# Decoder layer with self-attention, rotary cross-attention and mixture of experts

A Trainium2 kernel in raw Bass, and a series of changes to it. Each change is traced through the code, then its result is given.

The kernel has three builders: self-attention over pairs of batch items, cross-attention over 32 items against 1500 context positions, and routed experts. In cross-attention every engine runs `period(n, u, it)` as a software pipeline: keys of item `n + 2` are projected and rotated, values, row maxima and stacked operands of item `n + 1` are made, item `n` is scored, exponentiated and multiplied with its values, and item `n - 1` gets its last value product, is transposed and normalised. Keys are split into a high part `kh` and a low part `kl`, and the sync engine's transfers stack both in `kst`, so that one matmul sums the products and a row carrying minus the maximum. Double buffers are indexed by the parity of the item, and PSUM banks such as `k_bank` are shared between jobs. Semaphores whose counts only rise order the engines, with targets computed from the item number.

## The inputs

The reference program's inputs, by name, type and shape:

~~~text
x: float32 [32, 56, 128]
ctx_1024: float32 [32, 1500, 128]
L0_attn_Wq: float32 [128, 128]
L0_attn_Wk: float32 [128, 128]
L0_attn_Wv: float32 [128, 128]
L0_attn_Wo: float32 [128, 128]
L0_xattn_wq: float32 [128, 128]
L0_xattn_bq: float32 [128]
L0_xattn_wk: float32 [128, 128]
L0_xattn_bk: float32 [128]
L0_xattn_wv: float32 [128, 128]
L0_xattn_bv: float32 [128]
L0_xattn_wo: float32 [128, 128]
L0_xattn_bo: float32 [128]
L0_ffn_w_router: float32 [8, 128]
L0_ffn_w_gate: float32 [256, 128]
L0_ffn_w_down: float32 [8, 128, 256]
~~~

## The kernel

This version passes the check below. Parts that the changes do not touch are left out, as marked.

~~~python
from contextlib import ExitStack
import concourse.bass as bass
from concourse import mybir
F32 = mybir.dt.float32
F32R = mybir.dt.float32r
U32 = mybir.dt.uint32
ALU = mybir.AluOpType
ACT = mybir.ActivationFunctionType
AX = mybir.AxisListType
B, T, D, H, S = 32, 56, 128, 16, 1500
DH = D // H
NT = B // 2
HALF = 64
HT = H * T
KT, NK = 125, 12
NE, FH = 8, 256
CAPACITY = -(-B * T * 5 // (NE * 4))
KC, NKC = 500, 3
NG = HT // 128
HG = 4
VW = DH + 1
EPS = 1e-5
PACK = [("ident", 128), ("causal", T), ("mask_nat", H), ("mask_split", H), ("mask_stack", HG), ("mask_m", NG),
# ... lines 24 to 26 left out
PACK_AT = {}
PACK_N = 0
# ... lines 29 to 31 left out
def wait(eng, sem, value):
    if isinstance(value, int) and value <= 0:
        return
    eng.wait_ge(sem, value)
# ... lines 36 to 49 left out
def build_self_attention(nc, x_dram, pack, xres, qh, q3, fresh):
    with ExitStack() as ctx:
        sb = lambda name, shape, dt=F32: ctx.enter_context(nc.sbuf_tensor(name, shape, dt))
        sem = lambda name: ctx.enter_context(nc.semaphore("a_" + name))
        bank = [ctx.enter_context(nc.psum_tensor(f"a_bank{i}", [128, 512], F32)) for i in range(8)]
# ... lines 55 to 72 left out
        ql = sb("a_ql", [128, B, T])
        names = ("x_in pads ln var_ready std_ready rstd ytile_ready yT_mm yT_copied prj_mm prj_copied kblk_ready s_mm "
                 "masked max_ready shifted exp_done pT_mm pT_copied pv_mm den_ready inv_ready on_ready oT_mm oT_copied "
                 "out_mm x_added y2_ready y2T_mm y2T_copied q_mm q_biased q_rot q_sum q_high q_low q3_in").split()
# ... lines 77 to 79 left out
        FIRST, LAST = -2, NT
        def periods(eng, period):
            period(-2, 2)
            period(-1, 3)
            with eng.Fori(0, 3) as it:
                for u in range(4):
                    period(4 * it + u, u)
            for p in range(12, NT):
                period(p, p % 4)
        def has(p):
            return not isinstance(p, int) or 0 <= p < NT
        @block.sync
        def _(sp):
            xv = x_dram.rearrange("(i two) t d -> two t i d", two=2)
            sp.wait_ge(s["pads"], 1)
            sp.dma_start(xres[0:T, :, :], xv[0]).then_inc(s["x_in"], 16)
            sp.dma_start(xres[HALF:HALF + T, :, :], xv[1]).then_inc(s["x_in"], 16)
            sp.wait_ge(s["q_high"], 1)
            for half in range(2):
                for g in range(4):
                    src = slice(64 * half + 16 * g, 64 * half + 16 * g + 16)
                    for quad in range(2):
                        dst = slice(32 * quad + 16 * half, 32 * quad + 16 * half + 16)
                        sp.dma_start(q3[dst, g, :, :], qh[src, :, :]).then_inc(s["q3_in"], 16)
            sp.wait_ge(s["q_low"], 1)
            for half in range(2):
                for g in range(4):
                    src = slice(64 * half + 16 * g, 64 * half + 16 * g + 16)
                    dst = slice(64 + 16 * half, 80 + 16 * half)
                    sp.dma_start(q3[dst, g, :, :], ql[src, :, :]).then_inc(s["q3_in"], 16)
            sp.wait_ge(s["q3_in"], 16 * 24)
        @block.gpsimd
        def _(pool):
            pool.wait_ge(s["pack_in"], 16)
            def period(p, u):
                q, b = p + 2, u % 2
                if has(q):
                    pool.wait_ge(s["prj_copied"], 3 * q + 1)
                    wait(pool, s["s_mm"], q - 1)
                    for a in range(2):
                        kT = prj[:, (u + 2) % 4, 128 + HALF * a:128 + HALF * a + T]
                        nc.gpsimd.tensor_tensor(kblk[:, b, a, :, :], mid(kT, H), last(w("mask_nat"), T),
                                                ALU.mult).then_inc(s["kblk_ready"], 1)
            periods(pool, period)
        @block.scalar
        def _(act):
            act.wait_ge(s["var_ready"], 1)
            nc.scalar.activation(stats[:, 3, :], stats[:, 2, :], ACT.Sqrt).then_inc(s["std_ready"], 1)
            def period(p, u):
                q, r = p + 2, p + 1
                if has(p):
                    act.wait_ge(s["pT_mm"], p + 1)
                    wait(act, s["pv_mm"], p)
                    for c in range(2):
                        ins = nc.scalar.activation(pT[:, 4 * c:4 * c + 4, :].rearrange("p h t -> p (h t)"),
                                                   bank[4 + c][:, :], ACT.Copy)
                    ins.then_inc(s["pT_copied"], 1)
                if has(q):
                    act.wait_ge(s["yT_mm"], q + 1)
                    wait(act, s["prj_mm"], q - 1)
                    nc.scalar.activation(yT[:, u % 2, :], bank[0][:, 0:128], ACT.Copy).then_inc(s["yT_copied"], 1)
                    act.wait_ge(s["prj_mm"], q + 1)
                    nc.scalar.activation(prj[:, (u + 2) % 4, :], bank[1][:, 0:256], ACT.Copy).then_inc(s["prj_copied"], 1)
                    for odd in range(2):
                        rows = slice(HALF * odd, HALF * odd + T)
                        nc.scalar.activation(
                            vblk[rows, (u + 2) % 4, :, :, odd, :].rearrange("p a j d -> p (a j) d"),
                            bank[1][rows, 256:512].rearrange("p (aj two d) -> p aj two d", two=2, d=DH)[:, :, odd, :],
                            ACT.Copy).then_inc(s["prj_copied"], 1)
                if has(r):
                    act.wait_ge(s["shifted"], r + 1)
                    a = att[:, (u + 1) % 2, :, 0:T]
                    nc.scalar.activation(a, a, ACT.Exp, scale=float(DH) ** -0.5).then_inc(s["exp_done"], 1)
                if has(p):
                    act.wait_ge(s["oT_mm"], p + 1)
                    wait(act, s["out_mm"], p)
                    nc.scalar.activation(oT[:, :], bank[6][:, 128:256], ACT.Copy).then_inc(s["oT_copied"], 1)
            periods(act, period)
            act.wait_ge(s["var_ready"], 2)
            nc.scalar.activation(stats[:, 3, :], stats[:, 2, :], ACT.Sqrt).then_inc(s["std_ready"], 1)
            for c in range(4):
                act.wait_ge(s["y2T_mm"], c + 1)
                nc.scalar.activation(y2T[:, 4 * c:4 * c + 4, :].rearrange("p i t -> p (i t)"), bank[c][:, :],
                                     ACT.Copy).then_inc(s["y2T_copied"], 1)
            for c in range(4):
                act.wait_ge(s["q_mm"], c + 1)
                nc.scalar.activation(qa[:, 8 * c:8 * c + 8, :],
                                     bank[4 + c][:, :].rearrange("p (b t) -> p b t", t=HALF)[:, :, 0:T],
                                     ACT.Identity, bias=w("bq")).then_inc(s["q_biased"], 1)
            act.wait_ge(s["q_sum"], 1)
            nc.scalar.activation(qh[:, :, :].bitcast(F32R), qb[:, :, :], ACT.Copy).then_inc(s["q_high"], 1)
        @block.tensor
        def _(pe):
            pe.wait_ge(s["pack_in"], 16)
            def period(p, u):
# ... lines 175 to 187 left out
                if has(r):
                    pe.wait_ge(s["kblk_ready"], 2 * (r + 1))
                    wait(pe, s["masked"], r)
                    for hh in range(2):
                        for a in range(2):
                            ins = nc.tensor.matmul(
# ... lines 194 to 196 left out
                                start=True, stop=True)
                    ins.then_inc(s["s_mm"], 1)
                if has(q):
                    pe.wait_ge(s["yT_copied"], q + 1)
# ... lines 201 to 237 left out
        def _(dve):
# ... lines 239 to 255 left out
            done = norm(0, False)
            dve.wait_ge(s["pack_in"], 16)
            def period(p, u):
                q, r, b = p + 2, p + 1, u % 2
                if has(q):
                    wait(dve, s["yT_mm"], q - 1)
                    at = bass.ds(q, 1) if not isinstance(q, int) else slice(q, q + 1)
                    nc.vector.tensor_tensor(ytile[:, b, :].unsqueeze(1), xc[:, at, :],
                                            last(stats[:, 5, at], D), ALU.mult).then_inc(s["ytile_ready"], 1)
                if has(p):
                    dve.wait_ge(s["exp_done"], p + 1)
                    nc.vector.tensor_reduce(small[:, 2, :], att[:, b, :, 0:T], AX.X, ALU.add).then_inc(s["den_ready"], 1)
                    dve.wait_ge(s["den_ready"], p + 1)
                    nc.vector.reciprocal(small[:, 3, :], small[:, 2, :]).then_inc(s["inv_ready"], 1)
                if has(r):
                    dve.wait_ge(s["s_mm"], r + 1)
                    wait(dve, s["pT_mm"], r - 1)
                    a = att[:, (u + 1) % 2, :, 0:T]
                    for hh in range(2):
                        ins = nc.vector.tensor_tensor(
                            a[:, 8 * hh:8 * hh + 8, :], bank[2 + hh][:, 0:HT // 2].rearrange("p (h t) -> p h t", t=T),
                            mid(w("causal"), 8), ALU.add)
                    ins.then_inc(s["masked"], 1)
                    dve.wait_ge(s["masked"], r + 1)
                    nc.vector.tensor_reduce(small[:, 0, :], a, AX.X, ALU.max).then_inc(s["max_ready"], 1)
                    dve.wait_ge(s["max_ready"], r + 1)
                    nc.vector.tensor_tensor(a, a, last(small[:, 0, :], T), ALU.subtract).then_inc(s["shifted"], 1)
                if has(p):
                    dve.wait_ge(s["pv_mm"], p + 1)
                    dve.wait_ge(s["inv_ready"], p + 1)
                    wait(dve, s["oT_mm"], p)
                    nc.vector.tensor_tensor(on[:, :].rearrange("p (h d) -> p h d", d=DH),
                                            bank[6][:, 0:128].rearrange("p (h d) -> p h d", d=DH),
                                            last(small[:, 3, :], DH), ALU.mult).then_inc(s["on_ready"], 1)
                    dve.wait_ge(s["out_mm"], p + 1)
                    at = bass.ds(p, 1) if not isinstance(p, int) else slice(p, p + 1)
                    nc.vector.tensor_tensor(xres[:, at, :], xres[:, at, :], bank[7][:, 0:128].unsqueeze(1),
                                            ALU.add).then_inc(s["x_added"], 1)
            periods(dve, period)
            dve.wait_ge(s["x_added"], NT)
            norm(done, True)
            nc.vector.tensor_tensor(xc[:, :, :], xc[:, :, :], last(stats[:, 5, :], D), ALU.mult)\
                .then_inc(s["y2_ready"], 1)
            dve.wait_ge(s["q_biased"], 4)
            sinq, lo, hi = w("sinq"), slice(0, 64), slice(64, 128)
            nc.vector.tensor_tensor(ql[lo, :, :], qa[hi, :, :], mid(sinq[hi], B), ALU.mult)
            nc.vector.tensor_tensor(ql[hi, :, :], qa[lo, :, :], mid(sinq[lo], B), ALU.mult)
            nc.vector.tensor_tensor(qb[:, :, :], qa[:, :, :], mid(w("cosq"), B), ALU.mult).then_inc(s["q_rot"], 1)
            dve.wait_ge(s["q_rot"], 1)
            nc.vector.tensor_tensor(qb[:, :, :], qb[:, :, :], ql[:, :, :], ALU.add).then_inc(s["q_sum"], 1)
            dve.wait_ge(s["q_high"], 1)
            nc.vector.tensor_tensor(ql[:, :, :], qb[:, :, :], qh[:, :, :], ALU.subtract).then_inc(s["q_low"], 1)
def build_cross_attention(nc, ctxT, rot, pack, qh, q3, oall):
    with ExitStack() as ctx:
        sb = lambda name, shape, dt=F32: ctx.enter_context(nc.sbuf_tensor(name, shape, dt))
        sem = lambda name: ctx.enter_context(nc.semaphore("b_" + name))
        psum = lambda name, shape: ctx.enter_context(nc.psum_tensor("b_" + name, shape, F32))
        w = lambda name: pack[:, PACK_AT[name][0]:PACK_AT[name][1]]
        ident = w("ident")
        max_bank = psum("max_bank", [128, 2, 512])
        exp_bank = psum("exp_bank", [128, 3, 512])
        o_bank = psum("o_bank", [128, 2, 2 * T])
        v_bank = psum("v_bank", [128, 512])
        k_bank = psum("k_bank", [128, 512])
        cosk = sb("b_cosk", [128, S])
        sink = sb("b_sink", [128, S])
        cx = sb("b_cx", [128, 2, S])
        kb = sb("b_kb", [128, S])
        kr = sb("b_kr", [128, S])
        ks = sb("b_ks", [128, S])
        kh = sb("b_kh", [128, 2, S], F32R)
        kl = sb("b_kl", [128, S], F32R)
        kst = sb("b_kst", [128, 2, 4, S], F32R)
        v = sb("b_v", [KT, 2, NK, H, VW])
        prob = sb("b_prob", [KT, 3, HT])
        qblk = sb("b_qblk", [128, 2, HT], F32R)
        qst = sb("b_qst", [128, 2, HT], F32R)
        part = sb("b_part", [128, NG, NKC])
        mx = sb("b_mx", [128, NG])
        osb = sb("b_osb", [128, 2, 2, HALF])
        inv = sb("b_inv", [128, 2, 4, 1])
        names = ("ctx_in0 ctx_in1 rot_in kst_in0 kst_in1 ones_ready k_mm k_copied v_mm v_copied cos_done sin_done k_sum "
                 "kh_done kl_done qblk_ready qst_ready maxs_mm chunk_max max_ready mT_mm row_ready s_mm exp_done pv_mm "
                 "o_copied oT_mm inv_ready o_ready").split()
        s = {name: sem(name) for name in names}
        kst_in, ctx_in = [s["kst_in0"], s["kst_in1"]], [s["ctx_in0"], s["ctx_in1"]]
        KDMA = 16 * 24
        NS, NM = 2 * NK, NG * NKC
        block = ctx.enter_context(nc.Block())
        def periods(eng, period):
            for n in range(-2, 2):
                period(n, n % 2, n // 2)
            with eng.Fori(1, B // 2 - 1) as it:
                for u in range(2):
                    period(2 * it + u, u, it)
            for n in range(B - 2, B + 1):
                period(n, n % 2, n // 2)
        def has(n):
            return not isinstance(n, int) or 0 <= n < B
        def row(n):
            return bass.ds(n, 1) if not isinstance(n, int) else slice(n, n + 1)
        @block.sync
        def _(sp):
            sp.dma_start(cx[:, 0, :], ctxT[0]).then_inc(ctx_in[0], 16)
            sp.dma_start(cx[:, 1, :], ctxT[1]).then_inc(ctx_in[1], 16)
            sp.dma_start(cosk[:, :], rot[0]).then_inc(s["rot_in"], 16)
            sp.dma_start(sink[:, :], rot[1]).then_inc(s["rot_in"], 16)
            def period(n, u, it):
                m, o = n + 1, 1 - u
                if has(n + 3):
                    nxt = ctxT[n + 3] if isinstance(n, int) else \
                        ctxT[bass.ds(sp.snap(n + 3), 1)].rearrange("o p s -> (o p) s")
                made, used = m + 1, 3 * (m + 1)
                if not isinstance(n, int):
                    made, used = sp.snap(made), sp.snap(used)
                if has(m):
                    sp.wait_ge(s["kh_done"], made)
                    for part_, dsts in (("h", (0, 64)), ("l", (32,))):
                        if part_ == "l":
                            sp.wait_ge(s["kl_done"], made)
                        src = kh[:, o, :] if part_ == "h" else kl
                        for half in range(2):
                            for g in range(4):
                                at = slice(64 * half + 16 * g, 64 * half + 16 * g + 16)
                                for d in dsts:
                                    sp.dma_start(kst[d + 16 * half:d + 16 * half + 16, o, g, :].bitcast(F32),
                                                 src[at, :].bitcast(F32)).then_inc(kst_in[o], 16)
                if has(n + 3) and (not isinstance(n, int) or n >= -1):
                    sp.wait_ge(s["v_mm"], used)
                    sp.wait_ge(s["k_mm"], used)
                    sp.dma_start(cx[:, o, :], nxt).then_inc(ctx_in[o], 16)
            for n in range(-2, 2):
                period(n, n % 2, n // 2)
            with sp.Fori(1, B // 2 - 2) as it:
                for u in range(2):
                    period(2 * it + u, u, it)
            for n in range(B - 4, B):
                period(n, n % 2, n // 2)
        @block.gpsimd
        def _(pool):
            nc.gpsimd.memset(kst[96:128, :, :, :].bitcast(F32), 1.0).then_inc(s["ones_ready"], 1)
            pool.wait_ge(s["ones_ready"], 2)
            pool.wait_ge(s["rot_in"], 32)
            def block_queries(n, b):
                wait(pool, s["maxs_mm"], NM * (n - 1))
                nc.gpsimd.tensor_tensor(qblk[:, b, :].rearrange("p (h t) -> p h t", t=T),
                                        qh[:, row(n), :].broadcast_to([128, H, T]),
                                        last(w("mask_split"), T), ALU.mult).then_inc(s["qblk_ready"], 1)
            def period(n, u, it):
                m, k, o = n + 1, n + 2, 1 - u
                if has(m):
                    wait(pool, s["s_mm"], NS * (m - 1))
                    for g in range(4):
                        nc.gpsimd.tensor_tensor(
                            qst[0:96, o, HG * T * g:HG * T * (g + 1)].rearrange("p (h t) -> p h t", t=T),
                            q3[:, g, row(m), :].broadcast_to([96, HG, T]),
                            last(w("mask_stack")[0:96], T), ALU.mult).then_inc(s["qst_ready"], 1)
                if has(k):
                    pool.wait_ge(s["k_copied"], 3 * (k + 1))
                    wait(pool, s["kl_done"], k)
                    wait(pool, s["kh_done"], k)
                    nc.gpsimd.tensor_tensor(kr[:, :], kb[:, :], cosk[:, :], ALU.mult).then_inc(s["cos_done"], 1)
                    pool.wait_ge(s["cos_done"], k + 1)
                    pool.wait_ge(s["sin_done"], k + 1)
                    nc.gpsimd.tensor_tensor(kr[:, :], kr[:, :], ks[:, :], ALU.add).then_inc(s["k_sum"], 1)
                    block_queries(k, u)
                    pool.wait_ge(s["kh_done"], k + 1)
                    wait(pool, kst_in[1 - u], KDMA * (it + u + 1))
                    nc.gpsimd.tensor_tensor(kl[:, :], kr[:, :], kh[:, u, :].bitcast(F32), ALU.subtract)\
                        .then_inc(s["kl_done"], 1)
            periods(pool, period)
        V_SLOT = {0: 0, 2: 1, 4: 2}
        K_SLOT = {1: 0, 3: 1, 5: 2}
        M_SLOT = [range(0, 2)] + [range(2 * i, 2 * i + 2) for i in range(1, 9)] + [range(18, 21)]
        @block.scalar
        def _(act):
            def period(n, u, it):
                m, k, o = n + 1, n + 2, 1 - u
                for kt in range(NK):
                    if has(n):
                        wait(act, s["pv_mm"], NK * n + kt - 2)
                        for hh in range(2):
                            c = NS * n + 2 * kt + hh
                            act.wait_ge(s["s_mm"], c + 1)
                            nc.scalar.activation(prob[:, kt % 3, HT // 2 * hh:HT // 2 * (hh + 1)],
                                                 exp_bank[0:KT, (2 * kt + hh) % 3, 0:HT // 2],
                                                 ACT.Exp).then_inc(s["exp_done"], 1)
                    if kt == 1 and has(n - 1):
                        act.wait_ge(s["pv_mm"], NK * n)
                        wait(act, s["oT_mm"], n - 1)
                        nc.scalar.activation(osb[:, :, :, 0:T].rearrange("p j a t -> p (j a) t"),
                                             o_bank[:, :, :].rearrange("p j (a t) -> p (j a) t", t=T), ACT.Copy).then_inc(s["o_copied"], 1)
                    if kt in V_SLOT and has(m):
                        q = V_SLOT[kt]
                        act.wait_ge(s["v_mm"], 3 * m + q + 1)
                        wait(act, s["pv_mm"], NK * n)
                        if q == 0 and isinstance(n, int) and n <= 0:
                            act.wait_ge(s["ones_ready"], 2)
                        nc.scalar.activation(
                            v[:, o, 4 * q:4 * q + 4, :, 0:DH].rearrange("p k h d -> p (k h) d"),
                            v_bank[0:KT, :].rearrange("p (kh d) -> p kh d", d=DH), ACT.Copy).then_inc(s["v_copied"], 1)
                    if kt in K_SLOT and has(k):
                        q = K_SLOT[kt]
                        act.wait_ge(s["k_mm"], 3 * k + q + 1)
                        wait(act, s["cos_done"], k)
                        wait(act, s["sin_done"], k)
                        nc.scalar.activation(kb[:, KC * q:KC * (q + 1)], k_bank[:, 0:KC], ACT.Identity,
                                             bias=w("bk")).then_inc(s["k_copied"], 1)
                if has(k):
                    act.wait_ge(s["k_sum"], k + 1)
                    wait(act, s["maxs_mm"], NM * (k - 1))
                    wait(act, kst_in[u], KDMA * (it + 1))
                    nc.scalar.activation(kh[:, u, :], kr[:, :], ACT.Copy).then_inc(s["kh_done"], 1)
            periods(act, period)
        @block.tensor
        def _(pe):
            pe.wait_ge(s["ones_ready"], 2)
            def products(n, u, kt):
                pe.wait_ge(s["exp_done"], NS * n + 2 * kt + 2)
                if kt == 0:
                    pe.wait_ge(s["v_copied"], 3 * (n + 1))
                    wait(pe, s["o_copied"], n)
                for j in range(H // 2):
                    ins = nc.tensor.matmul(
                        o_bank[32 * (j % 4):32 * (j % 4) + 2 * VW, j // 4, 0:2 * T],
                        v[:, u, kt, 2 * j:2 * j + 2, :].rearrange("p h d -> p (h d)"),
                        prob[:, kt % 3, 2 * T * j:2 * T * (j + 1)],
                        start=(kt == 0 and j < 4), stop=(kt == NK - 1), skip_group_check=True)
                ins.then_inc(s["pv_mm"], 1)
            def period(n, u, it):
                m, k, o = n + 1, n + 2, 1 - u
                for kt in range(NK):
                    if has(n):
                        if kt == 0:
                            pe.wait_ge(s["qst_ready"], 4 * (n + 1))
                            pe.wait_ge(s["row_ready"], n + 1)
                            pe.wait_ge(kst_in[u], KDMA * (it + 1))
                        for hh in range(2):
                            wait(pe, s["exp_done"], NS * n + 2 * kt + hh - 2)
                            for g in range(2 * hh, 2 * hh + 2):
                                ins = nc.tensor.matmul(
                                    exp_bank[0:KT, (2 * kt + hh) % 3, HG * T * (g % 2):HG * T * (g % 2 + 1)],
                                    kst[:, u, g, KT * kt:KT * (kt + 1)], qst[:, u, HG * T * g:HG * T * (g + 1)],
                                    start=True, stop=True)
                            ins.then_inc(s["s_mm"], 1)
                        if kt > 0:
                            products(n, u, kt - 1)
                    if kt == 0 and has(n - 1):
                        products(n - 1, o, NK - 1)
                    if kt == 1 and has(n - 1):
                        pass
                    if kt in V_SLOT and has(m):
                        q = V_SLOT[kt]
                        if q == 0:
                            pe.wait_ge(ctx_in[o], 16 * ((it + u) + 1))
                            wait(pe, s["row_ready"], m)
                        wait(pe, s["v_copied"], 3 * m + q)
                        for j in range(4):
                            ins = nc.tensor.matmul(v_bank[0:KT, 128 * j:128 * j + 128],
                                                   cx[:, o, KT * (4 * q + j):KT * (4 * q + j + 1)], w("xwv"),
                                                   start=True, stop=True)
                        ins.then_inc(s["v_mm"], 1)
                    if kt in K_SLOT and has(k):
                        q = K_SLOT[kt]
                        if q == 0:
                            pe.wait_ge(ctx_in[u], 16 * (it + 2))
                            wait(pe, s["o_ready"], n - 1)
                        wait(pe, s["k_copied"], 3 * k + q)
                        nc.tensor.matmul(k_bank[:, 0:KC], w("xwk"), cx[:, u, KC * q:KC * (q + 1)],
                                         start=True, stop=True).then_inc(s["k_mm"], 1)
                    if kt == 6 and has(n - 1):
                        pe.wait_ge(s["o_copied"], n)
                        wait(pe, s["k_copied"], min_rows(n))
                        wait(pe, s["o_ready"], n - 1)
                        for j in range(2):
                            ins = nc.tensor.transpose(k_bank[:, 128 * j:128 * j + 128],
                                                      osb[:, j, :, :].rearrange("p a t -> p (a t)"), ident)
                        ins.then_inc(s["oT_mm"], 1)
                    if kt < len(M_SLOT) and has(m):
                        if kt == 0:
                            pe.wait_ge(s["kh_done"], m + 1)
                            pe.wait_ge(s["qblk_ready"], m + 1)
                        for c in M_SLOT[kt]:
                            g, q = divmod(c, NKC)
                            wait(pe, s["chunk_max"], NM * m + c - 1)
                            nc.tensor.matmul(max_bank[:, (o + c) % 2, 0:KC], qblk[:, o, 128 * g:128 * g + 128],
                                             kh[:, o, KC * q:KC * (q + 1)], start=True, stop=True)\
                                .then_inc(s["maxs_mm"], 1)
                    if kt == NK - 1 and has(m):
                        pe.wait_ge(s["max_ready"], m + 1)
                        pe.wait_ge(s["v_copied"], 3 * (m + 1))
                        nc.tensor.transpose(v_bank[0:NG, 0:128], mx[:, :], ident).then_inc(s["mT_mm"], 1)
            def min_rows(n):
                return min(3 * (n + 3), 3 * B) if isinstance(n, int) else 3 * (n + 3)
            periods(pe, period)
        @block.vector
        def _(dve):
            nc.vector.memset(v[:, :, :, :, DH:VW], 1.0)
            nc.vector.memset(qst[96:128, :, :].bitcast(F32), 0.0)
            nc.vector.memset(osb[:, :, :, :], 0.0)
            nc.vector.memset(o_bank[:, :, :], 0.0).then_inc(s["ones_ready"], 1)
            dve.wait_ge(s["rot_in"], 32)
            lo, hi = slice(0, 64), slice(64, 128)
            def period(n, u, it):
                m, k, o = n + 1, n + 2, 1 - u
                for kt in range(NK):
                    if kt < len(M_SLOT) and has(m):
                        if kt == 0:
                            wait(dve, s["max_ready"], m)
                        for c in M_SLOT[kt]:
                            dve.wait_ge(s["maxs_mm"], NM * m + c + 1)
                            nc.vector.tensor_reduce(part[:, c // NKC, c % NKC:c % NKC + 1],
                                                    max_bank[:, (o + c) % 2, 0:KC], AX.X, ALU.max)\
                                .then_inc(s["chunk_max"], 1)
                    if kt == 6 and has(k):
                        dve.wait_ge(s["k_copied"], 3 * (k + 1))
                        wait(dve, s["k_sum"], k)
                        nc.vector.tensor_tensor(ks[lo, :], kb[hi, :], sink[hi, :], ALU.mult)
                        nc.vector.tensor_tensor(ks[hi, :], kb[lo, :], sink[lo, :], ALU.mult).then_inc(s["sin_done"], 1)
                    if kt == 7 and has(n - 1):
                        dve.wait_ge(s["oT_mm"], n)
                        for a in range(2):
                            ov = k_bank[HALF * a:HALF * a + T, 0:256].rearrange("p (j q r) -> p j q r", j=2, r=32)
                            nc.vector.reciprocal(inv[HALF * a:HALF * a + T, :, :, :],
                                                 ov[:, :, :, VW * a + DH:VW * a + VW]).then_inc(s["inv_ready"], 1)
                        dve.wait_ge(s["inv_ready"], 2 * n)
                        dst = oall[HALF * o:HALF * o + T, row_tile(n - 1, it, u), :]\
                            .rearrange("p i (j q a d) -> p (i j) q a d", j=2, a=2, d=DH)
                        for a in range(2):
                            ov = k_bank[HALF * a:HALF * a + T, 0:256].rearrange("p (j q r) -> p j q r", j=2, r=32)
                            ins = nc.vector.tensor_tensor(dst[:, :, :, a, :], ov[:, :, :, VW * a:VW * a + DH],
                                                          inv[HALF * a:HALF * a + T, :, :, :]
                                                          .broadcast_to([T, 2, 4, DH]), ALU.mult)
                        ins.then_inc(s["o_ready"], 1)
                if has(m):
                    dve.wait_ge(s["chunk_max"], NM * (m + 1))
                    wait(dve, s["mT_mm"], m)
                    nc.vector.tensor_reduce(mx[:, :], part[:, :, :], AX.X, ALU.max, negate=True)\
                        .then_inc(s["max_ready"], 1)
                    dve.wait_ge(s["mT_mm"], m + 1)
                    dve.wait_ge(s["ones_ready"], 2)
                    wait(dve, s["s_mm"], NS * (m - 1))
                    nc.vector.tensor_tensor(qst[96:96 + NG, o, :].rearrange("p (g r) -> p g r", r=128),
                                            mid(v_bank[0:NG, 0:128], NG), last(w("mask_m")[0:NG], 128),
                                            ALU.mult).then_inc(s["row_ready"], 1)
            def row_tile(n, it, u):
                t = it if u == 1 else it - 1
                return bass.ds(t, 1) if not isinstance(t, int) else slice(t, t + 1)
            periods(dve, period)
def build_experts(nc, pack, wd_dram, xres, oall, out_dram):
    with ExitStack() as ctx:
        sb = lambda name, shape, dt=F32: ctx.enter_context(nc.sbuf_tensor(name, shape, dt))
        sem = lambda name: ctx.enter_context(nc.semaphore("c_" + name))
        bank = [ctx.enter_context(nc.psum_tensor(f"c_bank{i}", [128, 512], F32)) for i in range(8)]
        w = lambda name: pack[:, PACK_AT[name][0]:PACK_AT[name][1]]
        ident = w("ident")
        oT = sb("c_oT", [128, NT, 128])
        xc = sb("c_xc", [128, NT, D])
        sq = sb("c_sq", [128, NT, D])
        yT = sb("c_yT", [128, NT, 128])
        stats = sb("c_stats", [128, 6, NT])
        brow = sb("c_brow", [1, D])
        ones = sb("c_ones", [128, 128])
        logit = sb("c_logit", [128, NT, NE])
        top = sb("c_top", [128, NT, 8])
        topi = sb("c_topi", [128, NT, 8], U32)
        topf = sb("c_topf", [128, NT, 8])
        hot = sb("c_hot", [128, 3, NT, NE])
        ex = sb("c_ex", [128, NT, NE])
        cum = sb("c_cum", [128, NT, NE])
        off = sb("c_off", [128, NT, NE])
        g = sb("c_g", [128, 10, NT])
        comb = sb("c_comb", [128, NT, NE])
        wd = sb("c_wd", [128, 2, NE * D])
        hid = sb("c_hid", [128, 2, 2, 128])
        acc = sb("c_acc", [128, NT, D])
        names = ("ready brow_mm brow_ready oT_mm oT_copied o_mm x_added ln var_ready std_ready rstd y_ready yT_mm "
                 "yT_copied lg_mm r wd_in ex_ready gap_ready exp2_done cum_mm comb_ready h_mm h_done e_mm e_done out_in").split()
        s = {name: sem(name) for name in names}
        block = ctx.enter_context(nc.Block())
        @block.tensor
        def _(pe):
            pe.wait_ge(s["ready"], 2)
            nc.tensor.matmul(bank[7][0:1, 0:D], w("bv"), w("xwo"), start=True, stop=True).then_inc(s["brow_mm"], 1)
            for c in range(4):
                for j in range(4):
                    ins = nc.tensor.transpose(bank[c][:, 128 * j:128 * j + 128], oall[:, 4 * c + j, :], ident)
                ins.then_inc(s["oT_mm"], 1)
            pe.wait_ge(s["brow_ready"], 1)
            for c in range(4):
                pe.wait_ge(s["oT_copied"], c + 1)
                if c == 3:
                    pe.wait_ge(s["x_added"], 0 + 1)
                for j in range(4):
                    o = bank[4 + c % 3][:, 128 * j:128 * j + 128]
                    nc.tensor.matmul(o, oT[:, 4 * c + j, :], w("xwo"), start=True, stop=False)
                    ins = nc.tensor.matmul(o, ones[0:1, :], brow[0:1, :], start=False, stop=True)
                ins.then_inc(s["o_mm"], 1)
            pe.wait_ge(s["y_ready"], 1)
            for c in range(4):
                for j in range(4):
                    ins = nc.tensor.transpose(bank[c][:, 128 * j:128 * j + 128], xc[:, 4 * c + j, :], ident)
                ins.then_inc(s["yT_mm"], 1)
            for i in range(NT):
                if i % 4 == 0:
                    pe.wait_ge(s["yT_copied"], i // 4 + 1)
                ins = nc.tensor.matmul(bank[7][:, NE * i:NE * i + NE], yT[:, i, :], w("wr"), start=True, stop=True)
            ins.then_inc(s["lg_mm"], 1)
            pe.wait_ge(s["r"], 4)
            hots = hot[:, 2, :, :].rearrange("p i e -> p (i e)")
            nc.tensor.matmul(bank[0][:, 0:NT * NE], w("tri"), hots, start=True, stop=True)
            nc.tensor.matmul(bank[1][:, 0:NT * NE], ones[:, :], hots, start=True, stop=True).then_inc(s["cum_mm"], 1)
            def tile(i, u):
                wait(pe, s["h_done"], 2 * i)
                at = bass.ds(i, 1) if not isinstance(i, int) else slice(i, i + 1)
                for f in range(2):
                    nc.tensor.matmul(bank[6 + f][:, 0:128], w("wg")[:, 128 * f:128 * f + 128],
                                     yT[:, at, :].rearrange("p i t -> p (i t)"), start=True, stop=True)\
                        .then_inc(s["h_mm"], 1)
            def experts(i, u):
                pe.wait_ge(s["h_done"], 2 * i + 2)
                wait(pe, s["e_done"], i - 1)
                for c in range(2):
                    for f in range(2):
                        ins = nc.tensor.matmul(bank[2 + 2 * u + c][:, :], hid[:, u, f, :],
                                               wd[:, f, 512 * c:512 * c + 512], start=(f == 0), stop=(f == 1))
                ins.then_inc(s["e_mm"], 1)
            tile(0, 0)
            pe.wait_ge(s["wd_in"], 16)
            for i in range(2):
                tile(i + 1, 1 - i)
                experts(i, i)
            with pe.Fori(1, NT // 2 - 1) as it:
                for u in range(2):
                    tile(2 * it + u + 1, 1 - u)
                    experts(2 * it + u, u)
            tile(NT - 1, 1)
            experts(NT - 2, 0)
            experts(NT - 1, 1)
        @block.scalar
        def _(act):
            for c in range(4):
                act.wait_ge(s["oT_mm"], c + 1)
                nc.scalar.activation(oT[:, 4 * c:4 * c + 4, :].rearrange("p i t -> p (i t)"), bank[c][:, :],
                                     ACT.Copy).then_inc(s["oT_copied"], 1)
            act.wait_ge(s["var_ready"], 1)
            nc.scalar.activation(stats[:, 3, :], stats[:, 2, :], ACT.Sqrt).then_inc(s["std_ready"], 1)
            for c in range(4):
                act.wait_ge(s["yT_mm"], c + 1)
                nc.scalar.activation(yT[:, 4 * c:4 * c + 4, :].rearrange("p i t -> p (i t)"), bank[c][:, :],
                                     ACT.Copy).then_inc(s["yT_copied"], 1)
            act.wait_ge(s["gap_ready"], 1)
            nc.scalar.activation(ex[:, :, :], ex[:, :, :], ACT.Exp).then_inc(s["ex_ready"], 1)
            nc.scalar.activation(g[:, 1, :], g[:, 0, :], ACT.Exp).then_inc(s["exp2_done"], 1)
            def tile(i, u):
                for f in range(2):
                    act.wait_ge(s["h_mm"], 2 * i + f + 1)
                    if f == 0:
                        wait(act, s["e_mm"], i - 1)
                    nc.scalar.activation(hid[:, u, f, :], bank[6 + f][:, 0:128], ACT.Silu).then_inc(s["h_done"], 1)
            tile(0, 0)
            tile(1, 1)
            with act.Fori(1, NT // 2) as it:
                for u in range(2):
                    tile(2 * it + u, u)
        @block.vector
        def _(dve):
# ... lines 723 to 791 left out
            def tile(i, u):
                at = bass.ds(i, 1) if not isinstance(i, int) else slice(i, i + 1)
                dve.wait_ge(s["e_mm"], i + 1)
                for e in range(NE):
# ... lines 796 to 804 left out
                    else:
                        ins.then_inc(s["e_done"], 1)
            with dve.Fori(0, NT // 2) as it:
                for u in range(2):
                    tile(2 * it + u, u)
        @block.sync
        def _(sp):
            sp.dma_start(wd[:, :, :], wd_dram).then_inc(s["wd_in"], 16)
            ov = out_dram.rearrange("(i two) t d -> two t i d", two=2)
            for c in range(4):
                sp.wait_ge(s["e_done"], 4 * (c + 1))
                at = slice(4 * c, 4 * c + 4)
                sp.dma_start(ov[0][:, at, :], acc[0:T, at, :]).then_inc(s["out_in"], 16)
                sp.dma_start(ov[1][:, at, :], acc[HALF:HALF + T, at, :]).then_inc(s["out_in"], 16)
            sp.wait_ge(s["out_in"], 16 * 8)
def build(nc, x, ctxT, rot, packed, wd, out):
    with ExitStack() as ctx:
        sb = lambda name, shape, dt=F32: ctx.enter_context(nc.sbuf_tensor(name, shape, dt))
# ... lines 823 to 826 left out
        fresh = {"pack_in": ctx.enter_context(nc.semaphore("pack_in"))}
# ... lines 828 to 831 left out
            def _(sp):
                sp.dma_start(pack[:, :], packed).then_inc(fresh["pack_in"], 16)
            @block.vector
            def _(dve):
                nc.vector.memset(oall[:, :, :], 0.0)
# ... lines 837 to 839 left out
def kernel(x, ctx_1024, L0_attn_Wq, L0_attn_Wk, L0_attn_Wv, L0_attn_Wo, L0_xattn_wq, L0_xattn_bq, L0_xattn_wk,
# ... lines 841 to 846 left out
    def tables(length, inverse, factor):
# ... lines 848 to 858 left out
        return np.tile(cos, (2 * H, 1)), np.concatenate([np.tile(sin, (H, 1)), -np.tile(sin, (H, 1))])
# ... lines 860 to 895 left out
    args = [nc.dram_tensor(k, v.shape, mybir.dt.from_np(v.dtype), kind="ExternalInput").ap()
            for k, v in arrays.items()]
    out = nc.dram_tensor("out", (B, T, D), F32, kind="ExternalOutput").ap()
# ... lines 899 to 902 left out
~~~

## The check

Each version is built for the chip and then run in the instruction-level simulator with its race detector on. The run must end, and the outputs must be finite and agree with the reference within bounds. A version can fail by a data race (a PSUM bank conflict among them), a semaphore race, a deadlock, NaN or inf, wrong values, a read of memory that it has not written, or a refusal by the build. The simulator fills memory that was never written with NaN and refuses most reads of bytes that still belong to an earlier tile.

## Change 1, to the kernel above

~~~diff
--- before.py
+++ after.py
@@ -526,7 +526,6 @@
                     if kt == 6 and has(n - 1):
                         pe.wait_ge(s["o_copied"], n)
                         wait(pe, s["k_copied"], min_rows(n))
-                        wait(pe, s["o_ready"], n - 1)
                         for j in range(2):
                             ins = nc.tensor.transpose(k_bank[:, 128 * j:128 * j + 128],
                                                       osb[:, j, :, :].rearrange("p a t -> p (a t)"), ident)
~~~

The change deletes the tensor engine's wait on `o_ready` that stood before the `kt == 6` transposes of `osb` into `k_bank`. Two things are to be checked: whether in periods with `has(k)` the `K_SLOT` wait on `o_ready` orders the vector engine's earlier reads of `k_bank` before these transposes, and whether in the closing periods without `has(k)` those reads end before `k_bank` is rewritten.

In `periods` the counter `n` runs from -2 to 32, and `has(k)` holds for `n` up to 29. There the tensor engine meets `wait(pe, s["o_ready"], n - 1)` in the `K_SLOT` branch at `kt == 1`, ahead of `kt == 6` in its stream. `o_ready` rises by one per period from period 1, on the last vector read of `k_bank`, so `n - 1` covers period `n - 1`. The first place holds.

For `n` = 30 and 31, `pe.wait_ge(s["row_ready"], n + 1)` at `kt == 0` does the same work: the vector engine makes that count at the end of period `n - 1`, behind its `kt == 7` reads.

In period 32 `has(n)` is false and that wait is absent. The vector engine's period 31 reads `k_bank` for item 30 and, with `m` = 32, makes no further `row_ready`. Item 31's transposes wait for `o_copied` 32 and `k_copied` 96, scalar-engine counts that need no vector read of period 31. They can write `k_bank` while the `ALU.mult` still reads `ov` from that bank and quadrant: a data race.

Verdict: it fails with a data race.

Result: the version failed with a data race.

~~~text
PsumBankConflict: PSUM bank conflict (core 0): PE WRITE(b_k_bank) and the earlier DVE READ(b_k_bank) both use PSUM bank 7, partitions 0-31, and nothing orders them: the earlier instruction is DVE instruction #1103 and engine PE is only synchronized with DVE instructions through #1100. Two engines may not access one 2048-byte PSUM bank within the same 32-partition quadrant at the same time, reads included and whether or not their bytes overlap (here partitions 0-55 on DVE and 0-127 on PE): the bank is one single-ported RAM per partition and the hardware does not arbitrate. On trn2 the NEFF runs to completion and NRT reports TRAINIUM_NC_ERROR_TYPE_PSUM_COLLISION (NRT_EXEC_COMPLETED_WITH_ERR, code 1004), a colliding read can return corrupted data and a colliding Activation or DVE write is mostly dropped; measured for every pairing of a PE write, an Activation read or write and a DVE read or write in one block, clean across quadrants and across banks. Order the two with a semaphore wait, or put them on different banks. (neuron-cc's scheduler fences such pairs, in a pass concourse does not run; Tile serializes the accesses to each PSUM bank.)
[cut]
~~~

## Change 2, to the kernel above

~~~diff
--- before.py
+++ after.py
@@ -450,7 +450,7 @@
                         act.wait_ge(s["v_mm"], 3 * m + q + 1)
                         wait(act, s["pv_mm"], NK * n)
                         if q == 0 and isinstance(n, int) and n <= 0:
-                            act.wait_ge(s["ones_ready"], 2)
+                            act.wait_ge(s["ones_ready"], 1)
                         nc.scalar.activation(
                             v[:, o, 4 * q:4 * q + 4, :, 0:DH].rearrange("p k h d -> p (k h) d"),
                             v_bank[0:KT, :].rearrange("p (kh d) -> p kh d", d=DH), ACT.Copy).then_inc(s["v_copied"], 1)
~~~

The change lowers the count of `ones_ready` for which the scalar engine waits before its first copies into `v` from 2 to 1. Two things are to be checked: whether the copies into `v[..., 0:DH]` are ordered with, or disjoint from, the vector engine's memset of `v[..., DH:VW]`, and whether the memset of `osb` finishes before the scalar engine's first copy into `osb`.

`DH` is 128 // 16 = 8 and `VW` is 9, so the memset writes column 8 of each head in `v` and the scalar copies write columns 0 to 7: the bytes are disjoint. They are ordered as well. Item 0's first copy waits for `v_mm` 1, and the tensor engine makes it behind `pe.wait_ge(s["ones_ready"], 2)`. That 2 needs GpSimd's increment and the one on the vector engine's `o_bank` memset. The Trainium skill's PSUM page states that VectorE's queue is strict FIFO, so the memsets before it are finished.

The first copy into `osb` stands at `kt == 1` of period 1 and waits for `pv_mm` 12, again tensor-engine work behind the count of 2. The memset of `osb` precedes that of `o_bank` in the same queue.

A target of 1 has two possible producers. But in period -2 the scalar engine already waits for `k_mm` 1, which also lies behind the tensor engine's wait for 2. Both increments are in before the lowered wait is reached, so it cannot pass on one of them alone.

Verdict: it passes the check.

Result: the version passed the check.

## Change 3, to the kernel above

~~~diff
--- before.py
+++ after.py
@@ -464,7 +464,7 @@
                 if has(k):
                     act.wait_ge(s["k_sum"], k + 1)
                     wait(act, s["maxs_mm"], NM * (k - 1))
-                    wait(act, kst_in[u], KDMA * (it + 1))
+                    wait(act, kst_in[u], KDMA * it)
                     nc.scalar.activation(kh[:, u, :], kr[:, :], ACT.Copy).then_inc(s["kh_done"], 1)
             periods(act, period)
         @block.tensor
~~~

The change lowers the `kst_in[u]` count for which the scalar engine waits before writing `kh[:, u, :]` by one `KDMA`, to `KDMA * it`. Two things are to be checked: whether the tensor engine's `kst_in[u]` wait, carried by `s_mm`, orders item `n`'s transfers out of `kh[:, u, :]` before this write, and whether no such transfer is open in early periods where `wait` skips the target.

Item `n` has the parity `u` of item `k = n + 2`, and its 24 transfers of 16 counts bring `kst_in[u]` to `KDMA * (n // 2 + 1)`, which is `KDMA * (it + 1)`. At `kt == 0` of period `n` the tensor engine runs `pe.wait_ge(kst_in[u], KDMA * (it + 1))` before item `n`'s score matmuls, whose last matmul per half increments `s_mm`. In the same period the scalar engine waits for `s_mm` from `NS * n + 1` to `NS * n + 24` before its exponentials, all ahead of the write to `kh[:, u, :]`. So every one of item `n`'s transfers has landed, and the lowered wait is already met when it is reached.

`wait` skips targets of 0 or less, here at `n` = -2, -1, 0 and 1. At -2 and -1 the write is the first into its half of `kh`; items -2 and -1 do not exist, so no transfer reads it. At 0 and 1 `has(n)` is true and the `s_mm` chain stands. Its other readers in item `n` are the max matmuls, covered by `maxs_mm` at `NM * (k - 1)`, and GpSimd's subtraction into `kl`, covered by `k_sum`, since GpSimd waits for `kl_done` at `k` before it rewrites `kr`. Every transfer out of `kh` is ordered too.

Verdict: it passes the check.

Result: the version passed the check.

## Change 4, to the kernel above

~~~diff
--- before.py
+++ after.py
@@ -365,11 +365,12 @@
                 if has(n + 3):
                     nxt = ctxT[n + 3] if isinstance(n, int) else \
                         ctxT[bass.ds(sp.snap(n + 3), 1)].rearrange("o p s -> (o p) s")
-                made, used = m + 1, 3 * (m + 1)
+                made, scored, used = m + 1, NS * (m - 1), 3 * (m + 1)
                 if not isinstance(n, int):
-                    made, used = sp.snap(made), sp.snap(used)
+                    made, scored, used = sp.snap(made), sp.snap(scored), sp.snap(used)
                 if has(m):
                     sp.wait_ge(s["kh_done"], made)
+                    wait(sp, s["s_mm"], scored)
                     for part_, dsts in (("h", (0, 64)), ("l", (32,))):
                         if part_ == "l":
                             sp.wait_ge(s["kl_done"], made)
~~~

The change makes the sync engine also wait for `s_mm` to reach `NS * (m - 1)` before it issues item `m`'s transfers into `kst`. Two things are to be checked: whether the tensor engine reaches that count without needing any transfer queued behind the wait, and whether the snapped `scored` builds and holds its own period's target in the `Fori` body beside `made` and `used`.

`scored` is `NS * (m - 1)` = 24 * `n`, the scores of items 0 to `n - 1`. For these the tensor engine needs `kst` transfers of items up to `n - 1`. Through period `n - 1` its `K_SLOT` work needs context up to item `n + 1`, loaded in the sync engine's period `n - 2` or in its opening. Behind the new wait stand item `n + 1`'s transfers and the load of item `n + 3`, neither of which is needed.

The preceding wait even carries the count. `kh_done` at `m + 1` is made at the end of the scalar engine's period `n - 1`, after its exponentials waited for `s_mm` up to `NS * (n - 1) + 24`, which is 24 * `n`. The new wait is therefore met when it is reached.

At `n` = -1 and 0 the target is -24 and 0, and `wait` skips it. In the `Fori` body each call of `period(2 * it + u, u, it)` computes `scored` anew and passes it through `sp.snap` as it does `made` and `used`. The first pair gives 48 and 72, and the integer periods 28 to 30 continue at 672.

Verdict: it passes the check.

Result: the version passed the check.
